# A change to a kernel

A Trainium2 kernel in raw Bass. Each change is traced through the code before it is run; then its result is given, and at the end why.

## The inputs

From the reference program:

~~~python
kernel_name = 'mk_gnn_resnorm_d1_gnn_r8_f1b6d4'
~~~

The reference program's inputs, by name, type and shape:

~~~text
x: float32 [6250, 128]
src: int32 [200000]
dst: int32 [200000]
L0_gnn_Wq: float32 [2, 128, 128]
L0_gnn_bq: float32 [2, 128]
L0_gnn_Wk: float32 [2, 128, 128]
L0_gnn_bk: float32 [2, 128]
L0_gnn_Wv: float32 [2, 128, 128]
L0_gnn_bv: float32 [2, 128]
L0_gnn_Wo: float32 [2, 128, 128]
L0_gnn_bo: float32 [2, 128]
L0_gnn_Wpos: float32 [2, 128, 128]
L0_gnn_bpos: float32 [2, 128]
L0_gnn_Wdeg: float32 [2, 1, 128]
L0_gnn_bdeg: float32 [2, 128]
L0_gnn_ln1_g: float32 [2, 128]
L0_gnn_ln1_b: float32 [2, 128]
L0_gnn_ln2_g: float32 [2, 128]
L0_gnn_ln2_b: float32 [2, 128]
L0_gnn_W1: float32 [2, 128, 512]
L0_gnn_b1: float32 [2, 512]
L0_gnn_W2: float32 [2, 512, 128]
L0_gnn_b2: float32 [2, 128]
~~~

## The kernel

This version passes the check below. Parts that the changes do not touch are left out, as marked.

~~~python
from contextlib import ExitStack
import concourse.bass as bass
from concourse import mybir
ALU = mybir.AluOpType
ACT = mybir.ActivationFunctionType
AX_X = mybir.AxisListType.X
F32 = mybir.dt.float32
I32 = mybir.dt.int32
BF16 = mybir.dt.bfloat16
U8 = mybir.dt.uint8
P = 128
N, D, H, L, FF, E = 6250, 128, 8, 2, 512, 200000
HD = D // H
NT = -(-N // P)
NP = NT * P
LAST = N - (NT - 1) * P
T = 8
CH = T * P
# ... lines 19 to 31 stand in the diff
WORK = 5
CPT = -(-P * E // (N * CH))
LAG = 1
# ... lines 35 to 41 stand in the diff
TABLES = "natural_log_exp_and_others"
NODE_SLOT = 2 * CPT - 1
# ... lines 44 to 58 left out
def graph_transformer(nc, x, src, dst, Wq, bq, Wk, bk, Wv, bv, Wo, bo, Wpos, bpos, Wdeg, bdeg,
                      ln1_g, ln1_b, ln2_g, ln2_b, W1, b1, W2, b2, out):
    with ExitStack() as ctx:
        def sb(name, shape, dt=F32):
            return ctx.enter_context(nc.sbuf_tensor(name, shape, dt))
        def semaphore(name):
# ... lines 65 to 79 stand in the diff
        att_clip = sb("att_clip", [P, T, H])
        work = sb("work", [P, WORK, 5 * P + QKV + MW + 32])
        w_qkv = sb("w_qkv", [P, L, QKV])
        b_qkv = sb("b_qkv", [P, L, QKV])
        w_pos = sb("w_pos", [P, L, D])
# ... lines 85 to 89 left out
        cols = sb("cols", [P, L, 8 + FC])
        rows = sb("rows", [1, L, 2, D])
        zero_rows = sb("zero_rows", [QROWS - NP, D])
        ident = sb("ident", [P, P])
        down = sb("down", [P, P])
        up = sb("up", [P, P])
        ones = sb("ones", [P, P])
# ... lines 97 to 102 left out
        any_win = sb("any_win", [P, 2], I32)
        any_base = sb("any_base", [P, 1])
        win_rows = sb("win_rows", [1, NW, 2], I32)
# ... lines 106 to 120 stand in the diff
        msg = [scratch[:, 5 * CH + i * T * MW:5 * CH + (i + 1) * T * MW].rearrange("p (t m) -> p t m", t=T)
               for i in range(2)]
        accf = acc[:].rearrange("p w m -> p (w m)")
        in_acc = NW * MW // QKV
# ... lines 125 to 159 stand in the diff
        x_padded, digits_ready = semaphore("x_padded"), semaphore("digits_ready")
# ... lines 161 to 180 stand in the diff
        kv_out = [semaphore(f"kv_out{i}") for i in range(WORK)]
        q_out = [semaphore(f"q_out{i}") for i in range(WORK)]
        rows_out = [semaphore(f"rows_out{i}") for i in range(WORK)]
        own_step, own_score, own_exp, own_msg = (semaphore(f"own_{n}") for n in ("step", "score", "exp", "msg"))
        node_mm = {name: semaphore(f"node_{name}") for name in BANKED.values()}
        den_step, mean_ready, mean_col, res_added = (semaphore(n) for n in ("den_step", "mean_ready", "mean_col", "res_added"))
        stat_step, stat_ready, norm_step, norm_ready, norm_row = (
            semaphore(n) for n in ("stat_step", "stat_ready", "norm_step", "norm_ready", "norm_row"))
        hidden_ready, gelu_ready, ff_added, acc_cleared = (
            semaphore(n) for n in ("hidden_ready", "gelu_ready", "ff_added", "acc_cleared"))
        next_ready, deg_scaled, pos_ready, qkv_ready, x_added = (
            semaphore(n) for n in ("next_ready", "deg_scaled", "pos_ready", "qkv_ready", "x_added"))
# ... lines 193 to 201 left out
        def ws(j):
            w = work[:, j % WORK, :]
            o = 5 * P + QKV
            return (w[:, 0:P], w[:, P:2 * P], w[:, 2 * P:6 * P], w[:, 5 * P:o], w[:, o:o + MW], w[:, o + MW:o + MW + 32])
        def real(j):
# ... lines 207 to 214 stand in the diff
            def const(to, what):
                e.dma_start(to, what, allow_slow_non_contiguous=True).then_inc(weights_in, 16)
            for l in range(L):
                for i, (W, b) in enumerate(((Wq, bq), (Wk, bk), (Wv, bv))):
# ... lines 219 to 242 left out
        def wait_tables(e, l, of):
            if l == 0:
                for queue in range(2):
                    e.wait_ge(tables_out[2 * of + queue], 16 * len([g for g in groups if g[0] % 2 == queue]))
# ... lines 247 to 257 stand in the diff
                e.wait_ge(spread, n - 1)
            w = e.value_load(window[0:1, c:c + 1], min_val=0, max_val=NW - 1)
            e.dma_start(q_win[:, n % 2, :], q_table[l][bass.ds(w * HALF, P), :]).then_inc(q_in[n % 2], 16)
        def node_sync(e, l, j, k):
# ... lines 262 to 280 left out
            elif k == 24:
                e.wait_ge(qkv_ready, j + 1)
                e.dma_start(kv_table[l + 1][tile, :], qkv[:, D:QKV]).then_inc(kv_out[s], 16)
                e.dma_start(q_table[l + 1][tile, :], qkv[:, 0:D]).then_inc(q_out[s], 16)
        def all_written(e):
            for s in range(WORK):
# ... lines 287 to 314 stand in the diff
        def hist_product(e, s):
            e.wait_ge(hist_hot, 2 * s + 2)
            for k in range(HG):
# ... lines 318 to 320 left out
        def early_tensor(e, i):
            if i < NT:
                e.wait_ge(early_norm, i + 1)
                if i >= 2:
                    e.wait_ge(early_h, i - 1)
                e.transpose(psum[:, i % 2, 0:P], ws(i)[0], ident[:]).then_inc(early_t, 1)
            if 0 <= i - 1 < NT:
                j = i - 1
                e.wait_ge(early_h, j + 1)
                if j >= 1:
                    e.wait_ge(early_row, j)
                e.matmul(psum[:, 2, 0:P], w_pos[:, 0, :], ws(j)[1], start=True, stop=True).then_inc(early_pos, 1)
            if 0 <= i - 2 < NT:
                j = i - 2
                e.wait_ge(early_row, j + 1)
                if j >= 2:
# ... lines 337 to 379 stand in the diff
            for t in range(T):
                m = e.matmul(edge_sum, hot[n % 2][:, t, :], msg[n % 2][:, t, :], start=t == 0, stop=t == T - 1)
            m.then_inc(edge_summed, 1)
        def node_tensor(e, l, j, k, chunks):
            if k not in BANKED:
                return
            name = BANKED[k]
# ... lines 387 to 394 stand in the diff
                e.wait_ge(own_msg, nth(l, j, ""))
                if chunks:
# ... lines 397 to 430 left out
            elif name == "pos":
# ... lines 432 to 434 left out
                e.matmul(ps[:, 0:P], g[0:NT, 0:D], deg_zT[:], start=False, stop=True).then_inc(done, 1)
            elif name == "qkv":
                e.wait_ge(pos_ready, j + 1)
                e.matmul(ps[:, 0:QKV], row, w_qkv[:, l + 1, :], start=True, stop=True).then_inc(done, 1)
# ... lines 439 to 451 stand in the diff
            if i < NT:
                if i >= WORK:
                    e.wait_ge(early_copy, i - WORK + 1)
                e.activation(ws(i)[0], x_all[:, i, :], ACT.Identity, scale=rstd0[:, i:i + 1],
                             bias=shift0[:, i:i + 1]).then_inc(early_norm, 1)
            if 0 <= i - 1 < NT:
                j = i - 1
                e.wait_ge(early_t, j + 1)
                e.activation(ws(j)[1], psum[:, j % 2, 0:P], ACT.Identity, scale=cols[:, 0, 2:3],
                             bias=cols[:, 0, 3:4]).then_inc(early_h, 1)
            if 0 <= i - 2 < NT:
                j = i - 2
                e.wait_ge(early_pos, j + 1)
                e.activation(ws(j)[0], psum[:, 2, 0:P], ACT.Identity, bias=cols[:, 0, 6:7]).then_inc(early_row, 1)
            if 0 <= i - 3 < NT:
                j = i - 3
# ... lines 468 to 473 stand in the diff
                        allow_slow_non_contiguous=True).then_inc(bounds_in, 16)
            e.dma_start(last_i[0:1, NC - 1:NC], dst[E - 1:E].rearrange("(a b) -> a b", a=1)).then_inc(bounds_in, 16)
            e.wait_ge(pool_step, 8)
            for l in range(L):
# ... lines 478 to 510 stand in the diff
                      for at, i in ((9, 0), (16, 1)) if k == at]
        row_order = [(l, j, i) for l in range(L) for slot in node_steps(l) for j, k in slot
# ... lines 513 to 532 left out
        def node_scalar(e, l, j, k):
# ... lines 534 to 548 left out
            elif k == 12:
                e.wait_ge(node_mm["hidden_t"], i)
                e.activation(col, ps("hidden_t")[:, 0:P], ACT.Identity, scale=cols[:, l, 4:5],
                             bias=cols[:, l, 5:6]).then_inc(hidden_ready, 1)
            elif k == 14:
                e.wait_ge(node_mm["ff_in"], i)
                for f in range(FC):
                    a = e.activation(g[:, f * P:(f + 1) * P], ps("ff_in")[:, f * P:(f + 1) * P], ACT.Gelu,
                                     bias=cols[:, l, 8 + f:9 + f])
# ... lines 558 to 563 left out
            elif k == 19:
                e.wait_ge(node_mm["next_t"], j + 1)
                e.activation(col, ps("next_t")[:, 0:P], ACT.Identity, scale=cols[:, l + 1, 2:3],
                             bias=cols[:, l + 1, 3:4]).then_inc(next_ready, 1)
            elif k == 20:
                e.wait_ge(node_mm["ff_out"], i)
                e.activation(g[0:NT, 0:D], w_deg[:], ACT.Copy, scale=ident[0:NT, j:j + 1]).then_inc(deg_scaled, 1)
            elif k == 22:
                e.wait_ge(node_mm["pos"], j + 1)
                e.activation(row, ps("pos")[:, 0:P], ACT.Identity, bias=cols[:, l + 1, 6:7]).then_inc(pos_ready, 1)
        def scalar_edges(e):
# ... lines 575 to 588 stand in the diff
            def __init__(self, engine, sem, n=0):
# ... lines 590 to 594 left out
        def rsqrt(e, step, v, y, t):
            step(e.tensor_scalar, t.bitcast(I32), v.bitcast(I32), 1, None, ALU.logical_shift_right)
            step(e.tensor_scalar, y.bitcast(I32), t.bitcast(I32), -1.0, RSQRT_MAGIC, ALU.mult, ALU.add)
            for _ in range(NEWTON):
                step(e.tensor_tensor, t, y, y, ALU.mult)
                step(e.tensor_tensor, t, t, v, ALU.mult)
                step(e.tensor_scalar, t, t, -0.5, 1.5, ALU.mult, ALU.add)
                step(e.tensor_tensor, y, y, t, ALU.mult)
        def hist_step(e, s):
# ... lines 604 to 620 stand in the diff
            step(e.tensor_copy, wide, passes[:])
            step(e.tensor_scalar, passes[:], wide, 1.0, None, ALU.add)
            step(e.tensor_scalar, one_row[:, 1, :], wide, 1.0, None, ALU.add)
# ... lines 624 to 627 left out
            step(e.tensor_scalar, late, iota[0:1, 0:len(turns)], float(P), float(P), ALU.mult, ALU.add)
            step(e.tensor_tensor, late, first_i[:, CPT + LAG:NC:CPT], late, ALU.is_lt)
            step(e.tensor_reduce, one_row[:, 2, 1:2], late, AX_X, ALU.add)
# ... lines 631 to 661 stand in the diff
            step(e.tensor_tensor, w_pos[:], w_pos[:], ident[:].unsqueeze(1).to_broadcast([P, L, P]), ALU.add)
            e.tensor_tensor(cols[:, :, 6:7], cols[:, :, 0:1], cols[:, :, 1:2], ALU.add).then_inc(weights_ready, 1)
            e.tensor_scalar(work[:, 0, 0:P], ones[:], cols[:, 0, 7:8], None, ALU.mult).then_inc(wdeg_ready, 1)
# ... lines 665 to 675 left out
            step(e.tensor_tensor, shift0, mv[:, :, 0], rstd0, ALU.mult)
            e.tensor_scalar(shift0, shift0, -1.0, None, ALU.mult).then_inc(first_stats, 1)
            e.wait_ge(wz_sum, 1)
# ... lines 679 to 713 stand in the diff
            e.wait_ge(deg_ready, 1)
            e.memset(accf, 0.0).then_inc(acc_zero, 1)
        def make_products(e, l, c):
            n = l * NC + c
            e.wait_ge(spread, n + 1)
# ... lines 719 to 721 left out
            e.tensor_tensor(prod.rearrange("p (t d) -> p t d", t=T), q_edge[n % 2].rearrange("p (t d) -> p t d", t=T),
                            kv_ring[:, n % RING_KV, :, 0:D], ALU.mult).then_inc(prod_ready, 1)
        def make_scores(e, l, c):
# ... lines 725 to 731 stand in the diff
            e.wait_ge(score_raw, n + 1)
            e.tensor_tensor(att_ok[:], raw_att, raw_att, ALU.is_equal).then_inc(score_mid, 1)
# ... lines 734 to 752 stand in the diff
            row = acc[:, bass.ds(w, 1), :].rearrange("p a m -> p (a m)")
            e.wait_ge(edge_summed, n + 1)
# ... lines 755 to 764 left out
        def node_vector(e, l, j, k):
# ... lines 766 to 807 left out
            elif k == 17:
                e.wait_ge(norm_ready, norms(l, j, 1))
                to = row if l + 1 < L else col
                e.tensor_scalar(to, x_all[:, j, :], tiny[:, 6:7], tiny[:, 9:10], ALU.subtract, ALU.mult).then_inc(norm_row, 1)
            elif k == 24:
                e.wait_ge(node_mm["qkv"], j + 1)
                e.tensor_tensor(qkv, ps("qkv")[:, 0:QKV], b_qkv[:, l + 1, :], ALU.add).then_inc(qkv_ready, 1)
# ... lines 815 to 828 stand in the diff
                        make_messages(e, l, c)
# ... lines 830 to 833 left out
        def pool_first(e):
# ... lines 835 to 844 left out
            e.iota(win_rows[:, :, 1], pattern=[[1, NW]], base=0, channel_multiplier=0).then_inc(pool_step, 1)
            for j in range(NT):
                row = first_qkv(j, j + 1)[:, 0, :]
                e.wait_ge(early_copy, j + 1)
                e.tensor_tensor(row, row, b_qkv[:, 0, :], ALU.add).then_inc(early_qkv, 1)
# ... lines 850 to 855 stand in the diff
                e.wait_ge(msg_ready, n - RING_KV + 1)
            for t in range(T):
                e.indirect_dma_start(kv_ring[:, n % RING_KV, t, :], None, kv_table[l],
# ... lines 859 to 866 stand in the diff
                    gather(e, l, c)
# ... lines 868 to 875 left out
        def general_loads(e, l):
            n = general_n["sync"]
            window_number = e.alloc_register(f"window_number{l}")
            with e.Fori(0, NC) as c:
# ... lines 880 to 883 left out
                with e.Fori(0, count):
                    e.wait_ge(g_dve, e.snap(n) * DVE_OPS + 1)
                    w = e.snap(window_number, min_val=0, max_val=NW - 1)
                    edges = bass.ds(chunk * CH, CH)
# ... lines 888 to 1041 left out
~~~

## The check

Each version is built for the chip and then run in the instruction-level simulator with its race detector on. The run must end, and the outputs must be finite and agree with the reference within bounds. A version can fail by a data race, a semaphore race, a deadlock, NaN or inf, wrong values, a read of memory that it has not written, or a refusal by the build. The simulator fills memory that was never written with NaN and refuses most reads of bytes that still belong to an earlier tile. The race detector takes semaphore waits and drains, with what follows from them, as order. Queue order serves between TensorE's matmuls and transposes, except in the row-tile case below; on another engine it does not order a compute instruction's write after an earlier compute instruction's read, whatever the distance. It also counts as data races, when nothing orders them, two engines on one PSUM bank and 32-partition quadrant, reads included; two matmuls from different row tiles of one tiling mode into one bank and quadrant; and two Pool instructions in which different Q7 cores both read or both write the same 16 partitions, the cores being counted from each operand's start partition. A wait on an engine's compute instruction covers its earlier compute instructions. Most reads of SBUF or PSUM bytes last written under another tensor's name are refused, padding included.

## Change 1, to the kernel above

~~~diff
--- before.py
+++ after.py
@@ -19,13 +19,17 @@
 NC = -(-E // CH)
 EP = NC * CH
 HALF = P // 2
+SEG = 2 * CH
+NS = EP // SEG
+DIST = 5
 NW = (N - 1) // HALF + 1
 QROWS = (NW - 1) * HALF + P
 MW = D + H
 FC = FF // P
 QKV = 3 * D
 FAR = 1 << 14
-OUTSIDE = 255
+OUTSIDE = 255.0
+ROWS = 3
 LIMIT = 50.0
 EPS = 1e-5
 RING_KV = 4
@@ -35,7 +39,6 @@
 HG = 32
 HSTEPS = NC * T // HG
 HEAD_START = 8
-PLAN_AT = 24
 OUT_TILES = 6
 NEWTON = 3
 RSQRT_MAGIC = float(0x5F3759DF)
@@ -65,15 +68,16 @@
             return ctx.enter_context(nc.semaphore(name))
         kv_table = [nc.dram_tensor(f"kv_table{l}", [NP, 2 * D], F32).ap() for l in range(L)]
         q_table = [nc.dram_tensor(f"q_table{l}", [QROWS, D], F32).ap() for l in range(L)]
-        rel_table = nc.dram_tensor("rel_table", [EP], U8).ap()
+        plan_table = nc.dram_tensor("plan_table", [3, EP], BF16).ap()
         win_table = nc.dram_tensor("win_table", [NW, 2], I32).ap()
         x_all = sb("x_all", [P, NT, D])
         acc = sb("acc", [P, NW, MW])
         kv_ring = sb("kv_ring", [P, RING_KV, T, 2 * D])
         scratch = sb("scratch", [P, 5 * CH + 2 * T * MW])
         src_idx = sb("src_idx", [P, NC * T], I32)
-        rel = sb("rel", [P, NC, T], U8)
-        rel_b = sb("rel_b", [P, 2, CH], U8)
+        plan_mem = sb("plan_mem", [P, ROWS, CH], BF16)
+        plan = plan_mem[0:DIST]
+        place = sb("place", [DIST, P], BF16)
         q_win = sb("q_win", [P, 2, D])
         att = sb("att", [P, 2, T, H])
         att_ok = sb("att_ok", [P, T, H])
@@ -106,15 +110,15 @@
         iota_i = sb("iota_i", [P, P], I32)
         iota = sb("iota", [P, P])
         part = sb("part", [P, 1])
-        neg_part = sb("neg_part", [P, 1])
         small = sb("small", [P, 2])
         window = sb("window", [1, NC], I32)
         deg_z = sb("deg_z", [P, NT])
         deg_zT = sb("deg_zT", [NT, P])
-        by_chunk = sb("by_chunk", [1, 8, NC])
+        by_chunk = sb("by_chunk", [1, 7, NC])
         first_i, last_i, base_i = (by_chunk[:, i, :].bitcast(I32) for i in range(3))
-        base = by_chunk[:, 3, :]
-        one_row = by_chunk[:, 4:8, :]
+        one_row = by_chunk[:, 3:7, :]
+        seg_base = sb("seg_base", [P, 4])
+        place_cols = sb("place_cols", [P, 2 * DIST])
         hot = [scratch[:, i * CH:(i + 1) * CH].rearrange("p (t j) -> p t j", t=T) for i in range(2)]
         hotT = [scratch[:, (2 + i) * CH:(3 + i) * CH] for i in range(2)]
         prod = scratch[:, 4 * CH:5 * CH]
@@ -125,35 +129,45 @@
         def first_qkv(lo, hi):
             mem, first = (accf, 0) if lo < in_acc else (scratch, in_acc)
             return mem[:, (lo - first) * QKV:(hi - first) * QKV].rearrange("p (j n) -> p j n", n=QKV)
+        src_hi = plan_mem[:].rearrange("p r e -> p (r e)")[:, 0:NC * T]
         spare = scratch[:, (NT - in_acc) * QKV:]
         src_lo = spare[:, 0:NC * T // 2].bitcast(BF16)
         stat = spare[:, NC * T // 2:NC * T // 2 + 14 * NT]
         deg_w = stat[:, 0:6 * NT]
-        hist = kv_ring[:].rearrange("p a b c -> p (a b c)").bitcast(BF16)
-        n_lo, n_hi = HALF * HG, NP // HALF * HG
-        hist_lo = [hist[:, i * n_lo:(i + 1) * n_lo].rearrange("p (v g) -> p v g", g=HG) for i in range(2)]
-        hist_hi = [hist[:, 2 * n_lo + i * n_hi:2 * n_lo + (i + 1) * n_hi].rearrange("p (v g) -> p v g", g=HG)
-                   for i in range(2)]
-        iota_rep = hist[:, 2 * (n_lo + n_hi):2 * n_lo + 3 * n_hi].rearrange("p (v g) -> p v g", g=HG)
-        src_hi = hist[:, 2 * n_lo + 3 * n_hi:2 * n_lo + 3 * n_hi + NC * T]
-        src_digits = [hist[:, 2 * i * NC * T:2 * (i + 1) * NC * T].bitcast(I32) for i in range(2)]
-        dst_i = src_idx[:].rearrange("p (c t) -> p c t", t=T)
         raw = stat[:, 0:6 * NT].rearrange("p (j s) -> p j s", s=6)
         mv = stat[:, 6 * NT:8 * NT].rearrange("p (j s) -> p j s", s=2)
         var0, rstd0, tmp0, shift0 = (stat[:, (8 + i) * NT:(9 + i) * NT] for i in range(4))
         valid, deg, dev, sq, one = (deg_w[:, i * NT:(i + 1) * NT] for i in range(5))
-        halves = stat[0:HALF, 12 * NT:14 * NT]
+        hist = kv_ring[:].rearrange("p a b c -> p (a b c)").bitcast(BF16)
+        n_lo, n_hi = P * HG, NT * HG
+        hist_lo = [hist[:, i * n_lo:(i + 1) * n_lo].rearrange("p (v g) -> p v g", g=HG) for i in range(2)]
+        hist_hi = [hist[:, 2 * n_lo + i * n_hi:2 * n_lo + (i + 1) * n_hi].rearrange("p (v g) -> p v g", g=HG)
+                   for i in range(2)]
+        iota_rep = hist[:, 2 * (n_lo + n_hi):3 * n_lo + 2 * n_hi].rearrange("p (v g) -> p v g", g=HG)
+        src_digits = [hist[:, 2 * i * NC * T:2 * (i + 1) * NC * T].bitcast(I32) for i in range(2)]
+        early = work[:].rearrange("p s n -> p (s n)")
+        free = WORK * 2 * P
+        edge_r = early[0:NS, free:free + SEG]
+        plan_r, plan_h = (early[0:NS, free + SEG + i * CH:free + SEG + (i + 1) * CH].bitcast(BF16) for i in range(2))
+        seg_dst = scratch[0:NS, 0:SEG].bitcast(I32)
+        seg_src = scratch[0:NS, SEG:2 * SEG]
+        plan_l = scratch[0:NS, 2 * SEG:2 * SEG + CH].bitcast(BF16)
         psum = ctx.enter_context(nc.psum_tensor("psum", [P, 8, 512], F32))
         q_edge = [psum[:, 2 * i:2 * i + 2, :].rearrange("p b n -> p (b n)") for i in range(2)]
+        ex = [psum[:, 2 * i, 0:T * H].rearrange("p (t h) -> p t h", t=T) for i in range(2)]
         edge_sum = psum[:, 4, 0:MW]
-        counts = psum[0:HALF, 6, 0:NP // HALF]
+        apart = psum[:, 5, :]
+        counts = psum[:, 6, 0:NT]
         total = psum[:, 7, 0:1]
         def node_bank(m):
-            return psum[:, 5 + m % 3, :]
+            return psum[:, 6 + m % 2, :]
         bank_use, bank_order = node_banks()
         weights_in, x_in = semaphore("weights_in"), semaphore("x_in")
-        src_any_in, dst_in, src_in = semaphore("src_any_in"), semaphore("dst_in"), semaphore("src_in")
-        bounds_in, rel_out = semaphore("bounds_in"), semaphore("rel_out")
+        src_any_in, seg_dst_in, seg_src_in = semaphore("src_any_in"), semaphore("seg_dst_in"), semaphore("seg_src_in")
+        bounds_in, plan_out = semaphore("bounds_in"), semaphore("plan_out")
+        seg_float, seg_turned, idx_ready = semaphore("seg_float"), semaphore("seg_turned"), semaphore("idx_ready")
+        place_made, place_turned, place_ready = (semaphore(f"place_{n}") for n in ("made", "turned", "ready"))
+        edge_ready, part_cast = semaphore("edge_ready"), semaphore("part_cast")
         zero_out, win_out = semaphore("zero_out"), semaphore("win_out")
         tables_out = [semaphore(f"tables_out{i}") for i in range(4)]
         pool_step, dve_step = semaphore("pool_step"), semaphore("dve_step")
@@ -161,20 +175,19 @@
         hist_hot, hist_sum = semaphore("hist_hot"), semaphore("hist_sum")
         weights_ready, first_stats = semaphore("weights_ready"), semaphore("first_stats")
         wdeg_ready, wz_sum, wz_ready = semaphore("wdeg_ready"), semaphore("wz_sum"), semaphore("wz_ready")
-        base_ready, base_spread, rel_ready = semaphore("base_ready"), semaphore("base_spread"), semaphore("rel_ready")
         plan_ready = semaphore("plan_ready")
         early_norm, early_t, early_h, early_pos, early_row, early_mm, early_copy, early_qkv = (
             semaphore(f"early_{n}") for n in ("norm", "t", "h", "pos", "row", "mm", "copy", "qkv"))
         deg_ask, deg_got, deg_ready = semaphore("deg_ask"), semaphore("deg_got"), semaphore("deg_ready")
         first_rows, acc_zero = semaphore("first_rows"), semaphore("acc_zero")
         gathered = [semaphore(f"gathered{i}") for i in range(RING_KV)]
-        rel_in = [semaphore(f"rel_in{i}") for i in range(2)]
+        plan_in = [semaphore(f"plan_in{i}") for i in range(ROWS)]
+        plan_ones = semaphore("plan_ones")
         q_in = [semaphore(f"q_in{i}") for i in range(2)]
-        hotT_half, hotT_ready = semaphore("hotT_half"), semaphore("hotT_ready")
-        hot_ready, spread = semaphore("hot_ready"), semaphore("spread")
+        apart_made, apart_read, spread = semaphore("apart_made"), semaphore("apart_read"), semaphore("spread")
         prod_ready, score_raw, score_mid, score_ready = (
             semaphore(n) for n in ("prod_ready", "score_raw", "score_mid", "score_ready"))
-        exp_ready, msg_ready = semaphore("exp_ready"), semaphore("msg_ready")
+        exp_ready, den_ready, msg_ready = semaphore("exp_ready"), semaphore("den_ready"), semaphore("msg_ready")
         edge_summed, acc_added = semaphore("edge_summed"), semaphore("acc_added")
         own_in = [semaphore(f"own_in{i}") for i in range(WORK)]
         x_again = [semaphore(f"x_again{i}") for i in range(WORK)]
@@ -207,8 +220,15 @@
             return P if j < NT - 1 else LAST
         def heads(ap):
             return ap.rearrange("p (h d) -> p h d", d=HD)
+        def turn_fill(n, h):
+            l, c = divmod(n, NC)
+            return 4 * NC * l + h + (4 * c - 2 if c else 0)
+        def hot_fill(n, h):
+            l, c = divmod(n, NC)
+            return 4 * NC * l + h + (4 * c + 4 if c < NC - 1 else 4 * c + 2)
         def sync_first(e):
             e.dma_start(src_idx[:], src.rearrange("(p k) -> p k", p=P)).then_inc(src_any_in, 16)
+            e.dma_start(seg_src.bitcast(I32), src.rearrange("(p k) -> p k", p=NS)).then_inc(seg_src_in, 16)
             e.dma_start(x_all[:, 0:NT - 1, :], x[0:(NT - 1) * P, :].rearrange("(j p) f -> p j f", p=P)).then_inc(x_in, 16)
             e.wait_ge(x_padded, 1)
             e.dma_start(x_all[0:LAST, NT - 1, :], x[(NT - 1) * P:N, :]).then_inc(x_in, 16)
@@ -247,11 +267,11 @@
             else:
                 for s in range(WORK):
                     e.wait_ge((kv_out, q_out)[of][s], 16 * layer_uses(s))
-        def load_rel(e, l, c):
-            n = l * NC + c
-            if n >= 2:
-                e.wait_ge(hotT_half, n - 1)
-            e.dma_start(rel_b[:, n % 2, :], rel_table[c * CH:(c + 1) * CH].partition_broadcast(P)).then_inc(rel_in[n % 2], 16)
+        def load_plan(e, l, c):
+            n = l * NC + c
+            if n >= ROWS:
+                e.wait_ge(apart_made, hot_fill(l * NC + c - ROWS, T // 4 - 1) + 1)
+            e.dma_start(plan[0:3, n % ROWS, :], plan_table[:, c * CH:(c + 1) * CH]).then_inc(plan_in[n % ROWS], 16)
         def load_queries(e, l, c):
             n = l * NC + c
             if n >= 2:
@@ -287,28 +307,29 @@
                 e.wait_ge(rows_out[s], 16 * layer_uses(s))
                 e.wait_ge(kv_out[s], 16 * layer_uses(s))
                 e.wait_ge(q_out[s], 16 * layer_uses(s))
-            e.wait_ge(rel_out, 16)
+            e.wait_ge(plan_out, 48)
             e.wait_ge(zero_out, 16 * L)
             e.wait_ge(win_out, 16)
         def sync_edges(e):
-            e.wait_ge(rel_out, 16)
+            e.wait_ge(plan_out, 48)
+            e.wait_ge(plan_ones, 1)
             e.wait_ge(zero_out, 16 * L)
             for l in range(L):
+                for c in range(ROWS):
+                    load_plan(e, l, c)
                 wait_tables(e, l, 0)
                 wait_tables(e, l, 1)
                 slots = node_steps(l)
                 for c in range(2):
-                    load_rel(e, l, c)
                     load_queries(e, l, c)
-                for c in range(2, 4):
-                    load_rel(e, l, c)
-                load_queries(e, l, 2)
                 for u in range(max(2 * NC, len(slots))):
                     c = u // 2
-                    if u % 2 == 0 and c + 3 < NC:
-                        load_queries(e, l, c + 3)
-                    if u % 2 == 0 and c + 4 < NC:
-                        load_rel(e, l, c + 4)
+                    if u % 2 == 0 and c + 2 < NC:
+                        load_queries(e, l, c + 2)
+                    if u % 2 == 1 and c + 1 + ROWS < NC:
+                        load_plan(e, l, c + 1 + ROWS)
+                    if u == 0:
+                        load_plan(e, l, ROWS)
                     for j, k in slots[u] if u < len(slots) else []:
                         node_sync(e, l, j, k)
             all_written(e)
@@ -337,43 +358,65 @@
                     e.wait_ge(early_copy, j - 1)
                 e.matmul(psum[:, 3 + j % 2, 0:QKV], ws(j)[0], w_qkv[:, 0, :], start=True, stop=True).then_inc(early_mm, 1)
         def tensor_first(e):
+            e.wait_ge(pool_step, 3)
+            e.wait_ge(place_made, 1)
+            e.transpose(psum[0:DIST, 7, 0:P], place_cols[:, 0:DIST], ident[:]).then_inc(place_turned, 1)
+            e.wait_ge(seg_float, 1)
+            for g in range(4):
+                for i in range(4):
+                    m = e.transpose(psum[:, (0, 1, 3, 4)[g], i * NS:(i + 1) * NS],
+                                    seg_src.rearrange("q (h p t) -> q h t p", h=2, t=T)[:, g // 2, 4 * (g % 2) + i, :],
+                                    ident[0:NS, 0:NS])
+                m.then_inc(seg_turned, 1)
             e.wait_ge(digits_ready, 4)
             for s in range(HEAD_START):
                 hist_product(e, s)
             e.wait_ge(wdeg_ready, 1)
+            e.wait_ge(place_ready, 1)
             e.matmul(psum[:, 7, 0:QKV], work[:, 0, 0:P], w_qkv[:, 0, :], start=True, stop=True).then_inc(wz_sum, 1)
             e.wait_ge(pool_step, 5)
+            e.wait_ge(idx_ready, 4)
             for i in range(NT + 2):
                 if HEAD_START + i < HSTEPS:
                     hist_product(e, HEAD_START + i)
-                if i == PLAN_AT - HEAD_START:
-                    e.wait_ge(base_ready, 1)
-                    e.wait_ge(wz_ready, 1)
-                    e.matmul(psum[:, 7, 0:NC], ones[0:1, :], base, start=True, stop=True).then_inc(base_spread, 1)
                 early_tensor(e, i)
             e.wait_ge(deg_ask, 1)
-            split = halves.rearrange("p (j h) -> p j h", h=2)
-            e.matmul(psum[:, 7, 0:NT], ident[0:HALF, :], split[:, :, 0], start=True, stop=False)
-            e.matmul(psum[:, 7, 0:NT], up[0:HALF, :], split[:, :, 1], start=False, stop=True).then_inc(deg_got, 1)
+            e.matmul(total, ones[:], one[:, 0:1], start=True, stop=True).then_inc(deg_got, 1)
             e.wait_ge(deg_ask, 2)
-            e.matmul(total, ones[:], one[:, 0:1], start=True, stop=True).then_inc(deg_got, 1)
+            e.matmul(total, ones[:], one[:, 2:3], start=True, stop=True).then_inc(deg_got, 1)
             e.wait_ge(deg_ask, 3)
-            e.matmul(total, ones[:], one[:, 2:3], start=True, stop=True).then_inc(deg_got, 1)
-            e.wait_ge(deg_ask, 4)
             e.transpose(psum[0:NT, 7, 0:P], deg_z[:], ident[:]).then_inc(deg_got, 1)
+        def place_by_edge(e, l, c):
+            n = l * NC + c
+            e.wait_ge(plan_in[n % ROWS], 16 * (n // ROWS + 1))
+            for h in range(2):
+                k = turn_fill(n, h)
+                if k > 0:
+                    e.wait_ge(apart_read, k)
+                e.matmul(apart, place[:], plan[:, n % ROWS, h * 512:(h + 1) * 512], start=True, stop=True).then_inc(apart_made, 1)
+        def edge_by_place(e, l, c, h):
+            n = l * NC + c
+            k = hot_fill(n, h)
+            e.wait_ge(plan_in[n % ROWS], 16 * (n // ROWS + 1))
+            e.wait_ge(apart_read, k)
+            edges = plan[:, n % ROWS, :].rearrange("r (p t) -> r t p", t=T)
+            for t in range(4):
+                m = e.matmul(apart[:, t * P:(t + 1) * P], edges[:, 4 * h + t, :], place[:], start=True, stop=True)
+            m.then_inc(apart_made, 1)
         def spread_queries(e, l, c):
             n = l * NC + c
-            e.wait_ge(hotT_ready, n + 1)
+            e.wait_ge(apart_read, turn_fill(n, 1) + 1)
             e.wait_ge(q_in[n % 2], 16 * (n // 2 + 1))
             if n >= 2:
-                e.wait_ge(prod_ready, n - 1)
+                e.wait_ge(msg_ready, n - 1)
             hT = hotT[n % 2].rearrange("p (m t) -> p m t", t=T)
             for t in range(T):
                 m = e.matmul(q_edge[n % 2][:, t * P:(t + 1) * P], hT[:, :, t], q_win[:, n % 2, :], start=True, stop=True)
             m.then_inc(spread, 1)
         def sum_edges(e, l, c):
             n = l * NC + c
-            e.wait_ge(hot_ready, n + 1)
+            e.wait_ge(apart_read, hot_fill(n, 1) + 1)
+            e.wait_ge(den_ready, n + 1)
             e.wait_ge(msg_ready, n + 1)
             if n >= 1:
                 e.wait_ge(acc_added, n)
@@ -387,8 +430,8 @@
             m = bank_use[l, j, name]
             ps = node_bank(m)
             row, col, g, qkv, own, tiny = ws(j)
-            if m >= 3:
-                of_l, of_j, of = bank_order[m - 3]
+            if m >= 2:
+                of_l, of_j, of = bank_order[m - 2]
                 e.wait_ge(bank_read[of], nth(of_l, of_j, of))
             done = node_mm[name]
             if name == "sums":
@@ -439,13 +482,25 @@
         def tensor_edges(e):
             for l in range(L):
                 slots = node_steps(l)
+                place_by_edge(e, l, 0)
+                place_by_edge(e, l, 1)
+                edge_by_place(e, l, 0, 0)
+                edge_by_place(e, l, 0, 1)
                 spread_queries(e, l, 0)
                 for u in range(max(2 * NC, len(slots))):
                     c = u // 2
-                    if u % 2 == 0 and c + 1 < NC:
-                        spread_queries(e, l, c + 1)
-                    if u % 2 == 1 and c < NC:
-                        sum_edges(e, l, c)
+                    if u % 2 == 0:
+                        if c + 1 < NC:
+                            spread_queries(e, l, c + 1)
+                        if c + 2 < NC:
+                            place_by_edge(e, l, c + 2)
+                    else:
+                        if c + 1 < NC:
+                            edge_by_place(e, l, c + 1, 0)
+                        if c < NC:
+                            sum_edges(e, l, c)
+                        if c + 1 < NC:
+                            edge_by_place(e, l, c + 1, 1)
                     for j, k in slots[u] if u < len(slots) else []:
                         node_tensor(e, l, j, k, True)
         def early_scalar(e, i):
@@ -468,6 +523,7 @@
                 e.wait_ge(early_mm, j + 1)
                 e.copy(first_qkv(j, j + 1)[:, 0, :], psum[:, 3 + j % 2, 0:QKV]).then_inc(early_copy, 1)
         def scalar_first(e):
+            e.dma_start(seg_dst, dst.rearrange("(p k) -> p k", p=NS)).then_inc(seg_dst_in, 16)
             chunks = dst.rearrange("(a c n) -> a c n", a=1, n=CH)
             e.dma_start(first_i[0:1, :].unsqueeze(2), chunks[:, :, 0:1], allow_slow_non_contiguous=True).then_inc(bounds_in, 16)
             e.dma_start(last_i[0:1, 0:NC - 1].unsqueeze(2), chunks[:, 0:NC - 1, CH - 1:CH],
@@ -478,33 +534,53 @@
                 e.dma_start(q_table[l][NP:QROWS, :], zero_rows[:]).then_inc(zero_out, 16)
             e.wait_ge(pool_step, 10)
             e.dma_start(win_table.rearrange("(a w) b -> a w b", a=1), win_rows[:]).then_inc(win_out, 16)
-            e.wait_ge(digits_ready, 4)
-            e.dma_start(dst_i, dst.rearrange("(c p t) -> p c t", p=P, t=T)).then_inc(dst_in, 16)
+            e.wait_ge(seg_src_in, 16)
+            e.copy(seg_src, seg_src.bitcast(I32)).then_inc(seg_float, 1)
+            e.wait_ge(place_turned, 1)
+            e.copy(place[:], psum[0:DIST, 7, 0:P]).then_inc(place_ready, 1)
+            e.wait_ge(digits_ready, 2)
+            for g in range(4):
+                e.wait_ge(seg_turned, g + 1)
+                h, t = g // 2, 4 * (g % 2)
+                e.copy(src_idx[:].rearrange("p (q h t) -> p h t q", h=2, t=T)[:, h, t:t + 4, :],
+                       psum[:, (0, 1, 3, 4)[g], 0:4 * NS].rearrange("p (t q) -> p t q", t=4)).then_inc(idx_ready, 1)
+            e.wait_ge(edge_ready, 1)
+            e.copy(plan_r, edge_r).then_inc(part_cast, 1)
+            e.wait_ge(edge_ready, 3)
+            e.copy(plan_l, seg_dst).then_inc(part_cast, 1)
+            e.copy(plan_h, edge_r.bitcast(I32)).then_inc(part_cast, 1)
+            e.wait_ge(part_cast, 3)
+            for i, part_of in enumerate((plan_h, plan_l, plan_r)):
+                e.dma_start(plan_table[i].rearrange("(p k) -> p k", p=NS), part_of).then_inc(plan_out, 16)
             e.wait_ge(first_stats, 1)
             e.wait_ge(weights_ready, 1)
             e.wait_ge(wz_ready, 1)
             for i in range(NT + 3):
+                if i - 3 == in_acc:
+                    e.wait_ge(plan_out, 48)
                 early_scalar(e, i)
-                if i == PLAN_AT - HEAD_START + 1:
-                    e.wait_ge(rel_ready, 1)
-                    e.dma_start(rel_table.rearrange("(c p t) -> p c t", p=P, t=T), rel[:],
-                                allow_slow_non_contiguous=True).then_inc(rel_out, 16)
-                    e.dma_start(dst_i, src.rearrange("(c p t) -> p c t", p=P, t=T)).then_inc(src_in, 16)
             first_tables(e, 1)
-        def make_hotT(e, l, c):
-            n = l * NC + c
-            e.wait_ge(rel_in[n % 2], 16 * (n // 2 + 1))
+        def make_turn(e, l, c):
+            n = l * NC + c
             if n >= 2:
                 e.wait_ge(spread, n - 1)
-            e.activation(hotT[n % 2], rel_b[:, n % 2, :], ACT.Abs, bias=neg_part[:]).then_inc(hotT_half, 1)
-            e.wait_ge(hotT_half, n + 1)
-            e.activation(hotT[n % 2], hotT[n % 2], ACT.Relu, bias=1.0, scale=-1.0).then_inc(hotT_ready, 1)
+            for h in range(2):
+                e.wait_ge(apart_made, turn_fill(n, h) + 1)
+                e.activation(hotT[n % 2][:, h * 512:(h + 1) * 512], apart, ACT.Relu, bias=1.0, scale=-1.0).then_inc(apart_read, 1)
+        def make_hot(e, l, c, h):
+            n = l * NC + c
+            if n >= 2 and h == 0:
+                e.wait_ge(edge_summed, n - 1)
+            e.wait_ge(apart_made, hot_fill(n, h) + 1)
+            e.activation(hot[n % 2][:, 4 * h:4 * h + 4, :], apart.rearrange("p (t j) -> p t j", t=4), ACT.Relu,
+                         bias=1.0, scale=-1.0).then_inc(apart_read, 1)
         def make_exp(e, l, c):
             n = l * NC + c
             e.wait_ge(score_ready, n + 1)
+            e.activation(ex[n % 2], att[:, n % 2], ACT.Exp).then_inc(exp_ready, 1)
             if n >= 2:
                 e.wait_ge(edge_summed, n - 1)
-            e.activation(msg[n % 2][:, :, D:MW], att[:, n % 2], ACT.Exp).then_inc(exp_ready, 1)
+            e.activation(msg[n % 2][:, :, D:MW], att[:, n % 2], ACT.Exp).then_inc(den_ready, 1)
         def norms(l, j, i):
             return norm_order.index((l, j, i)) + 1
         norm_order = [(l, j, i) for l in range(L) for slot in node_steps(l) for j, k in slot
@@ -575,14 +651,20 @@
             for l in range(L):
                 slots = node_steps(l)
                 e.preload_act_table_set(TABLES)
-                for c in range(2):
-                    make_hotT(e, l, c)
+                make_turn(e, l, 0)
+                make_turn(e, l, 1)
+                make_hot(e, l, 0, 0)
+                make_hot(e, l, 0, 1)
                 for u in range(max(2 * NC, len(slots))):
                     c = u // 2
-                    if u % 2 == 0 and c < NC:
-                        make_exp(e, l, c)
-                    if u % 2 == 0 and c + 2 < NC:
-                        make_hotT(e, l, c + 2)
+                    if u % 2 == 0:
+                        if c < NC:
+                            make_exp(e, l, c)
+                        if c + 2 < NC:
+                            make_turn(e, l, c + 2)
+                    elif c + 1 < NC:
+                        make_hot(e, l, c + 1, 0)
+                        make_hot(e, l, c + 1, 1)
                     for j, k in slots[u] if u < len(slots) else []:
                         node_scalar(e, l, j, k)
         class Steps:
@@ -604,17 +686,15 @@
             g = slice(s * HG, (s + 1) * HG)
             if s >= 2:
                 e.wait_ge(hist_sum, s - 1)
-            e.tensor_tensor(hist_lo[s % 2], src_lo[:, g].unsqueeze(1).to_broadcast([P, HALF, HG]), iota_rep[:, 0:HALF, :],
+            e.tensor_tensor(hist_lo[s % 2], src_lo[:, g].unsqueeze(1).to_broadcast([P, P, HG]), iota_rep,
                             ALU.is_equal).then_inc(hist_hot, 1)
-            e.tensor_tensor(hist_hi[s % 2], src_hi[:, g].unsqueeze(1).to_broadcast([P, NP // HALF, HG]), iota_rep,
+            e.tensor_tensor(hist_hi[s % 2], src_hi[:, g].unsqueeze(1).to_broadcast([P, NT, HG]), iota_rep[:, 0:NT, :],
                             ALU.is_equal).then_inc(hist_hot, 1)
         def plan_chunks(e, step):
             shift = HALF.bit_length() - 1
             e.wait_ge(bounds_in, 48)
             step(e.tensor_scalar, window[:], first_i, shift, None, ALU.logical_shift_right)
             step(e.tensor_scalar, base_i, window[:], shift, None, ALU.logical_shift_left)
-            e.tensor_copy(base, base_i).then_inc(base_ready, 1)
-            e.wait_ge(base_ready, 1)
             step(e.tensor_tensor, passes[:], last_i, base_i, ALU.subtract)
             step(e.tensor_scalar, passes[:], passes[:], P.bit_length() - 1, None, ALU.logical_shift_right)
             wide = one_row[:, 0, :]
@@ -631,31 +711,52 @@
             step(e.scalar_tensor_tensor, out=one_row[:, 2, 2:3], in0=one_row[:, 2, 0:1], scalar=-float(NC),
                  in1=one_row[:, 2, 1:2], op0=ALU.add, op1=ALU.add)
             e.tensor_copy(irregular[:], one_row[:, 2, 2:3]).then_inc(plan_ready, 1)
-            whole = src_idx[:].bitcast(F32)
-            e.wait_ge(dst_in, 16)
-            e.wait_ge(base_spread, 1)
-            step(e.tensor_tensor, whole.rearrange("p (c t) -> p c t", t=T), dst_i,
-                 psum[:, 7, 0:NC].unsqueeze(2).to_broadcast([P, NC, T]), ALU.subtract)
-            e.tensor_scalar(rel[:].rearrange("p c t -> p (c t)"), whole, float(OUTSIDE), None, ALU.min).then_inc(rel_ready, 1)
+        def plan_edges(e, step):
+            shift = HALF.bit_length() - 1
+            first = seg_base[0:NS, 0:2]
+            e.wait_ge(seg_dst_in, 16)
+            step(e.tensor_scalar, first.bitcast(I32), seg_dst[:, ::CH], shift, None, ALU.logical_shift_right)
+            step(e.tensor_scalar, first.bitcast(I32), first.bitcast(I32), shift, None, ALU.logical_shift_left)
+            step(e.tensor_copy, seg_base[0:NS, 2:4], first.bitcast(I32))
+            for h in range(2):
+                step(e.tensor_scalar, edge_r[:, h * CH:(h + 1) * CH], seg_dst[:, h * CH:(h + 1) * CH],
+                     seg_base[0:NS, 2 + h:3 + h], OUTSIDE, ALU.subtract, ALU.min)
+            e.tensor_tensor(seg_dst, edge_r, edge_r, ALU.mult).then_inc(edge_ready, 1)
+            e.wait_ge(edge_ready, 1)
+            e.wait_ge(part_cast, 1)
+            e.tensor_scalar(edge_r.bitcast(I32), seg_dst, 8, None, ALU.logical_shift_right).then_inc(edge_ready, 1)
+            e.wait_ge(edge_ready, 2)
+            e.tensor_scalar(seg_dst, seg_dst, 255, None, ALU.bitwise_and).then_inc(edge_ready, 1)
+        def plan_places(e, step):
+            square, digit = (place_cols[:, DIST + i:DIST + i + 1] for i in range(2))
+            step(e.tensor_scalar, place_cols[:, 0:2], ones[:, 0:2], 256.0, None, ALU.mult)
+            step(e.tensor_scalar, place_cols[:, 1:2], ones[:, 0:1], 1.0, None, ALU.mult)
+            step(e.tensor_scalar, place_cols[:, 2:3], part[:], -2.0, None, ALU.mult)
+            step(e.tensor_tensor, square.bitcast(I32), part[:], part[:], ALU.mult)
+            step(e.tensor_scalar, digit.bitcast(I32), square.bitcast(I32), 255, None, ALU.bitwise_and)
+            step(e.tensor_copy, place_cols[:, 4:5], digit.bitcast(I32))
+            step(e.tensor_tensor, digit.bitcast(I32), square.bitcast(I32), digit.bitcast(I32), ALU.subtract)
+            e.tensor_copy(place_cols[:, 3:4], digit.bitcast(I32)).then_inc(place_made, 1)
         def vector_first(e):
             step = Steps(e, dve_step)
             e.memset(x_all[:, NT - 1, :], 0.0).then_inc(x_padded, 1)
-            e.wait_ge(pool_step, 1)
+            e.wait_ge(pool_step, 5)
             step(e.tensor_copy, iota[:], iota_i[:])
-            step(e.tensor_copy, iota_rep, iota_i[:, 0:NP // HALF].unsqueeze(2).to_broadcast([P, NP // HALF, HG]))
-            e.wait_ge(pool_step, 5)
             step(e.tensor_tensor, wz[:, 0:P], iota[:], ident[:], ALU.mult)
             step(e.tensor_reduce, part[:], wz[:, 0:P], AX_X, ALU.add)
-            step(e.tensor_scalar, neg_part[:], part[:], -1.0, None, ALU.mult)
+            plan_places(e, step)
             e.wait_ge(src_any_in, 16)
-            e.tensor_scalar(src_digits[0], src_idx[:], HALF - 1, None, ALU.bitwise_and).then_inc(digits_ready, 1)
-            e.tensor_scalar(src_digits[1], src_idx[:], HALF.bit_length() - 1, None, ALU.logical_shift_right).then_inc(digits_ready, 1)
+            e.tensor_scalar(src_digits[0], src_idx[:], P - 1, None, ALU.bitwise_and).then_inc(digits_ready, 1)
+            e.tensor_scalar(src_digits[1], src_idx[:], P.bit_length() - 1, None, ALU.logical_shift_right).then_inc(digits_ready, 1)
             e.wait_ge(digits_ready, 2)
             e.tensor_copy(src_lo, src_digits[0]).then_inc(digits_ready, 1)
             e.tensor_copy(src_hi, src_digits[1]).then_inc(digits_ready, 1)
             e.wait_ge(digits_ready, 4)
+            step(e.tensor_copy, iota_rep, iota_i[:].unsqueeze(2).to_broadcast([P, P, HG]))
             for s in range(HEAD_START):
                 hist_step(e, s)
+                if s == 2:
+                    plan_edges(e, step)
             e.wait_ge(weights_in, N_WEIGHTS)
             step(e.tensor_scalar, w_qkv[:, :, 0:D], w_qkv[:, :, 0:D], HD ** -0.5, None, ALU.mult)
             step(e.tensor_scalar, b_qkv[:, :, 0:D], b_qkv[:, :, 0:D], HD ** -0.5, None, ALU.mult)
@@ -679,35 +780,33 @@
             e.tensor_copy(wz[:], psum[:, 7, 0:QKV]).then_inc(wz_ready, 1)
             for s in range(HEAD_START, HSTEPS):
                 hist_step(e, s)
-                if s == PLAN_AT:
+                if s == HEAD_START:
                     plan_chunks(e, step)
             e.wait_ge(hist_sum, HSTEPS)
+            e.wait_ge(pool_step, 11)
             e.wait_ge(early_norm, NT)
-            e.tensor_copy(halves, counts).then_inc(deg_ask, 1)
+            step(e.scalar_tensor_tensor, out=deg, in0=counts, scalar=1.0, in1=valid, op0=ALU.add, op1=ALU.mult)
+            e.tensor_reduce(one[:, 0:1], deg, AX_X, ALU.add).then_inc(deg_ask, 1)
             e.wait_ge(deg_got, 1)
-            e.wait_ge(pool_step, 11)
-            step(e.scalar_tensor_tensor, out=deg, in0=psum[:, 7, 0:NT], scalar=1.0, in1=valid, op0=ALU.add, op1=ALU.mult)
-            e.tensor_reduce(one[:, 0:1], deg, AX_X, ALU.add).then_inc(deg_ask, 1)
-            e.wait_ge(deg_got, 2)
             step(e.tensor_scalar, one[:, 1:2], total, -1.0 / N, None, ALU.mult)
             step(e.scalar_tensor_tensor, out=dev, in0=deg, scalar=one[:, 1:2], in1=valid, op0=ALU.add, op1=ALU.mult)
             step(e.tensor_tensor, sq, dev, dev, ALU.mult)
             e.tensor_reduce(one[:, 2:3], sq, AX_X, ALU.add).then_inc(deg_ask, 1)
-            e.wait_ge(deg_got, 3)
+            e.wait_ge(deg_got, 2)
             step(e.tensor_scalar, one[:, 3:4], total, 1.0 / (N - 1), None, ALU.mult)
             rsqrt(e, step, one[:, 3:4], one[:, 4:5], one[:, 5:6])
             step(e.tensor_scalar, one[:, 6:7], one[:, 4:5], one[:, 3:4], 1e-6, ALU.mult, ALU.add)
             step(e.reciprocal, one[:, 7:8], one[:, 6:7])
             e.tensor_scalar(deg_z[:], dev, one[:, 7:8], None, ALU.mult).then_inc(deg_ask, 1)
-            e.wait_ge(deg_got, 4)
-            e.tensor_copy(deg_zT[:], psum[0:NT, 7, 0:P]).then_inc(deg_ready, 1)
-            e.wait_ge(deg_ask, 4)
+            e.wait_ge(deg_ask, 3)
             e.wait_ge(early_qkv, NT)
             for i, to, columns, n, lo, hi in table_parts:
                 for j in range(lo, hi):
                     row = first_qkv(j, j + 1)[:, 0, columns]
                     e.scalar_tensor_tensor(out=row, in0=wz[:, columns], scalar=deg_z[:, j:j + 1], in1=row,
                                            op0=ALU.mult, op1=ALU.add).then_inc(first_rows, 1)
+            e.wait_ge(deg_got, 3)
+            e.tensor_copy(deg_zT[:], psum[0:NT, 7, 0:P]).then_inc(deg_ready, 1)
             for of in range(2):
                 wait_tables(e, 0, of)
             e.wait_ge(first_rows, 2 * NT)
@@ -725,7 +824,7 @@
             n = l * NC + c
             raw_att = att[:, n % 2]
             if n >= 2:
-                e.wait_ge(exp_ready, n - 1)
+                e.wait_ge(den_ready, n - 1)
             e.wait_ge(prod_ready, n + 1)
             e.tensor_reduce(raw_att.rearrange("p t h -> p (t h)"), prod.rearrange("p (g d) -> p g d", d=HD), AX_X,
                             ALU.add).then_inc(score_raw, 1)
@@ -734,19 +833,15 @@
             e.tensor_scalar(att_clip[:], raw_att, -LIMIT, LIMIT, ALU.max, ALU.min).then_inc(score_mid, 1)
             e.wait_ge(score_mid, 2 * n + 2)
             e.tensor_tensor(raw_att, att_clip[:], att_ok[:], ALU.mult).then_inc(score_ready, 1)
-        def make_hot(e, l, c):
-            n = l * NC + c
+        def make_messages(e, l, c):
+            n = l * NC + c
+            m = msg[n % 2]
+            e.wait_ge(exp_ready, n + 1)
             if n >= 2:
                 e.wait_ge(edge_summed, n - 1)
-            e.tensor_tensor(hot[n % 2], rel[:, c, :].unsqueeze(2).to_broadcast([P, T, P]),
-                            iota[:].unsqueeze(1).to_broadcast([P, T, P]), ALU.is_equal).then_inc(hot_ready, 1)
-        def make_messages(e, l, c):
-            n = l * NC + c
-            m = msg[n % 2]
-            e.wait_ge(exp_ready, n + 1)
             e.tensor_tensor(m[:, :, 0:D].rearrange("p t (h d) -> p t h d", d=HD),
                             kv_ring[:, n % RING_KV, :, D:2 * D].rearrange("p t (h d) -> p t h d", d=HD),
-                            m[:, :, D:MW].unsqueeze(3).to_broadcast([P, T, H, HD]), ALU.mult).then_inc(msg_ready, 1)
+                            ex[n % 2].unsqueeze(3).to_broadcast([P, T, H, HD]), ALU.mult).then_inc(msg_ready, 1)
         def add_sums(e, l, c, cleared):
             n = l * NC + c
             w = e.value_load(window[0:1, c:c + 1], min_val=0, max_val=NW - 1)
@@ -815,14 +910,11 @@
         def vector_edges(e):
             for l in range(L):
                 slots = node_steps(l)
-                make_hot(e, l, 0)
                 for u in range(max(2 * NC, len(slots))):
                     c = u // 2
                     if u % 2 == 0 and c < NC:
                         make_products(e, l, c)
                         make_scores(e, l, c)
-                        if c + 1 < NC:
-                            make_hot(e, l, c + 1)
                     elif c < NC:
                         if c > 0:
                             add_sums(e, l, c - 1, NT if l > 0 and c == 1 else 0)
@@ -850,6 +942,8 @@
             e.wait_ge(early_norm, NT)
             e.affine_select(out=valid, in_=ones[:, 0:NT], pattern=[[-P, NT]], compare_op=ALU.is_ge, fill=0.0, base=N - 1,
                             channel_multiplier=-1).then_inc(pool_step, 1)
+            e.wait_ge(deg_ask, 1)
+            e.memset(plan, 1.0).then_inc(plan_ones, 1)
         def gather(e, l, c):
             n = l * NC + c
             if n >= RING_KV:
@@ -859,8 +953,7 @@
                                      bass.IndirectOffsetOnAxis(ap=src_idx[:, c * T + t:c * T + t + 1], axis=0)
                                      ).then_inc(gathered[n % RING_KV], 16)
         def pool_edges(e):
-            e.wait_ge(src_in, 16)
-            e.wait_ge(deg_got, 1)
+            e.wait_ge(idx_ready, 4)
             for l in range(L):
                 wait_tables(e, l, 0)
                 for c in range(NC):
~~~

### Trace

1. Hunks in diff order.
- Constants: SEG=2048, NS=98, DIST=5, ROWS=3, OUTSIDE float; PLAN_AT gone.
- DRAM: `rel_table` becomes `plan_table` [3, EP] BF16. SBUF: `rel`, `rel_b`, `neg_part` go; `plan_mem`, `place`, `seg_base`, `place_cols` come; `by_chunk` loses one row.
- Aliases: `src_hi` in `plan_mem`; `edge_r`, `plan_r`, `plan_h` in `work`; `seg_dst`, `seg_src`, `plan_l` in `scratch`; histogram digits split at 128.
- PSUM: `ex` in banks 0 and 2, `apart` in bank 5, node banks 6 and 7, `counts` 6, `total` 7.
- Semaphores: `apart_made`, `apart_read`, `den_ready`, `plan_in`, `plan_out`, `part_cast`, `edge_ready`, `idx_ready` and others.
- Sync: `load_plan` for `load_rel`. Tensor: place and segment transposes, fills of `apart`. Scalar: casts, plan DMAs, `make_turn`, `make_hot`, two exps. Vector: `plan_edges`, `plan_places`, one-hot removed. Pool: memset of `plan`.

2. Sizes. NC = 196, EP = 200704, 98*2048 = 200704. `src_idx` at [128, 1568] already took the whole of `src`, so `src` has EP entries and `p=NS` divides it. `src_hi` needs 1568 of 3072 bf16. Histogram: 2*(4096+1568)+4096 = 15424 bf16 within 16384. These fit.

3. Is the squared distance exact? `place` rows are 256, 1, -2p, p²-digit, digit; plan rows are h, l, r, 1, 1. The sum is r²-2pr+p². r, h, l are at most 255, -2p is even down to -254, and p²-digit is a multiple of 256 up to 62*256, so each is exact in bf16. `ACT.Relu, bias=1.0, scale=-1.0` then gives 1 at equality and 0 elsewhere. Values hold.

4. Source index order. `q (h p t) -> q h t p` puts edge (2q+h)*1024+8p+t on partition p, and the copy writes column (q h t) = (2q+h)*8+t, which is the column `gather` reads. Four transposes of 98 columns use 392 of 512 words. Banks 0, 1, 3, 4 are reused by `early_tensor` only after `e.wait_ge(idx_ready, 4)`. `digits_ready` 2 guards the overwrite of `src_idx`. No fault here.

5. Fill numbers of `apart`. Tensor order: turn(0)=0,1; turn(1)=2,3; hot(0)=4,5; turn(2)=6,7; hot(1)=8,9. The formulas give 4c-2+h and 4c+4+h, the same. Middle, c=100: turn(102)=406,407, hot(101)=408,409. Last: turn(195)=778,779, hot(194)=780,781, hot(195)=4*195+2=782,783. Layer 1 starts at 784. Scalar empties them in that order. Each fill after the first waits on `apart_read`, each read on `apart_made`, so bank 5 never has two engines.

6. `load_plan` slot n%3 waits for the last hot fill of n-3: chunk 3 waits for `apart_made` 6, which covers the turn fills of chunk 0. One load per semaphore is then in flight, since tensor's fill of n-3 waited on its full count. Rows 3 and 4 come from the Pool memset after `deg_ask` 1, and sync waits `plan_ones` before any load. Closed.

7. `ex` in bank 0 or 2. Scalar writes after `score_ready`, which follows the product read; Vector reads after `exp_ready`; `spread_queries(n)` waits `msg_ready` n-1, covering chunk n-2's read. `den_ready` guards `att` and the sum. Vector takes one PSUM input in `make_messages`. At u=2 the needed `msg_ready` 1 is made at Vector's u=1, so no cycle appears. Two node banks wait on use m-2; the step table and several readers are left out, so this cannot be traced fully.

8. `scratch` aliases. `seg_dst` 0:2048, `seg_src` 2048:4096, `plan_l` 4096:5120. `first_qkv` rows from in_acc = 13328//384 = 34 take 0:5760 of `scratch`. Scalar writes the first at i=37, behind `if i - 3 == in_acc: e.wait_ge(plan_out, 48)`. The stored digits and stats start at 5760. This half is guarded.

9. `work` aliases. Each slot has 640+384+136+32 = 1192 words, and `early` is the flat `(s n)` view of 5960. `free = WORK * 2 * P` is 1280. So `edge_r` is 1280:3328, `plan_r` 3328:4352, `plan_h` 4352:5376. `ws(j)[0]` and `ws(j)[1]` are the first 256 words of each slot, not packed together: slot 1 at 1192:1448, slot 2 at 2384:2640, slot 3 at 3576:3832, slot 4 at 4768:5024. Does the early phase write into the plan parts? Slot 3 lies wholly inside `plan_r`, and slot 4 wholly inside `plan_h`.

10. Who reads these bytes late? Scalar waits `part_cast` 3 and issues `e.dma_start(plan_table[i]..., part_of).then_inc(plan_out, 16)` for `plan_h`, `plan_l`, `plan_r`. Next come waits on `first_stats`, `weights_ready`, `wz_ready`, none of them incremented by these DMAs. At i=3, `early_scalar` runs `e.activation(ws(i)[0], x_all[:, i, :], ...)`; `if i >= WORK` is false, so there is no wait. It writes work words 3576:3704 on all partitions, while the DMA of `plan_r` reads them on partitions 0..97. At i=4 the same holds for 4768:4896 and `plan_h`; `ws(3)[1]` follows at i=4 behind `early_t` only.

11. Could another wait order it? `plan_out` is waited on at i=37 on Scalar, in `sync_edges` and in `all_written`, all later or on other queues that the early steps do not wait for. Per the Trainium skill's page "DMA: Bandwidth & Descriptors", the completion semaphore at its full increment is what shows the data has landed; issue from the same engine is not completion. So the write after the DMA read is unordered. The `edge_r` overlap with slots 1 and 2 is safe: its last readers and writers are behind `edge_ready` 3 and `part_cast` 3.

12. Space: plan_mem 6144 + place 256 + 56 bytes, less 1568 + 2048 + 784 + 4, grows about 2 KiB per partition. Allocations left out prevent a total; a build refusal stays possible but unshown.

13. Ranking. The `work` overlap in steps 9 to 11 exists on every schedule, since no wait orders the plan DMAs before the early writes of slots 3 and 4. It comes early, before the edge loop. The remaining doubts are the total space and the two node banks, neither supported by a printed line. The forecast is a data race between the `plan_r`/`plan_h` DMA reads and Scalar's early activations.

Verdict before the run: it fails with a data race (chance of passing: 5 in 100).

### Result

The version failed with a data race.

~~~text
RaceCondition: Single-core race (core 0)
WRITE(work) without proper synchronization with prior op READ(work) that updates plan_out to 48, but this WRITE only waited on plan_out >= 0. The prior op is SDMA packets on HWDGE queue of Activation (qActDynamicHW) engines 0,1,2,3,4,5,6,7,8,9,10,11,12,13 (#9 on engine 0).
Prior Instruction I-33923 : ACT DMACopy out=[dt.bfloat16@plan_table_set+401408:[[2048, 98], [1, 2048]]] in=[dt.bfloat16@work_set+6656:[[11920, 98], [1, 2048]]] queue=qActDynamicHW mode=Copy oob_is_err=True cce_op=AluOpType.bypass single_packet=False ant_dge_precooked=True  update:S[plan_out]+=16
Current Instruction I-33936 : ACT Activation out=[dt.float32@work_set+3576:[[5960, 128], [1, 128]]] in=[dt.float32@x_all_set+384:[[6272, 128], [1, 128]], dt.float32@scratch_set+7086:[[7296, 128], [1, 1]], dt.float32@scratch_set+6988:[[7296, 128], [1, 1]], 0] func=ActivationFunctionType.Identity  update:S[early_norm]++1
~~~

## Trying a fix

Step 10 found it: `plan_r` at `work_set+6656` bf16 is word 3328; the activation writes 3576:3704 at i=3. `plan_out` 48 must be waited there. Likewise `load_plan` precedes `wait_tables`, so Scalar's `make_turn` can overwrite table rows in `scratch` that DMAs still read.

~~~diff
--- before.py
+++ after.py
@@ -557,5 +557,5 @@
             e.wait_ge(wz_ready, 1)
             for i in range(NT + 3):
-                if i - 3 == in_acc:
+                if i == 3:
                     e.wait_ge(plan_out, 48)
                 early_scalar(e, i)
@@ -652,4 +652,7 @@
                 slots = node_steps(l)
                 e.preload_act_table_set(TABLES)
+                if l == 0:
+                    for of in range(2):
+                        wait_tables(e, l, of)
                 make_turn(e, l, 0)
                 make_turn(e, l, 1)
~~~

The wait at i=3 precedes the first writes to slots 3 and 4, and still precedes the `scratch` rows over `plan_l`. The table waits put `hotT` after the last table read. Both await DMAs that need nothing later from Scalar, so no cycle appears, and no memory is added. A hidden fault could remain in the two node banks, whose step table is left out. Chance of passing: 77 in 100.

The patched version passed the check.

The pass confirms the wait at i=3; the patched version was not run on a chip. It cures the overlap in `work` and keeps every buffer, but Scalar's early steps from i=3 no longer overlap the plan DMAs. The `wait_tables` hunk was not tested alone, and its race rests partly on the left-out `first_tables`; placing layer 0's `load_plan` calls after `wait_tables` would be another place to mend.

## Why change 1 failed

The deciding rule is on the Trainium skill's page "DMA: Bandwidth & Descriptors": only the full completion count tells that a DMA is done, and issuing it from the same engine does not. Before the change `work` held no plan data, so the early steps needed no such wait. A chip could therefore send overwritten values to `plan_table`; the harm was not run.

The trace in hindsight. The forecast was right, and steps 9 to 11 decided it.

Step 3 is false in "up to 62*256": 127² is 16129 and its digit is 1, so the top value is 63*256 = 16128, still exact in bf16.

Step 13 is false in "The remaining doubts are the total space and the two node banks". In layer 0 `load_plan` now runs before `wait_tables`, so `make_turn` and `make_hot` can write scratch 0:1024 and 2048:4096 while `first_qkv` rows in 0:5760 still feed the tables. Formerly `load_rel` followed `wait_tables`. The patched version adds the waits before `make_turn`; this race is likely, and no run showed it. Step 8's "This half is guarded" is too wide for the same reason: it checks the plan data against `first_qkv`, but not the later writes of `hot` and `hotT` over those rows.

The pass settles the doubt about space, since the patch adds no allocation. The node-bank part of step 7 rested on left-out lines.

To carry over. When a change lays new data over a strided work buffer, compute each old slot's word range from its stride, and look for a wait on the DMA's full count before the next write there. When a load moves ahead of a wait, check which later writes relied on that wait.
